# A change to a kernel

A Trainium2 kernel in raw Bass. Each change is traced through the code before it is run; then its result is given, and at the end why.

## The inputs

From the reference program:

~~~python
kernel_name = 'mk_vit_tower_d1_tok_img768_r4_baa32f'
~~~

The reference program's inputs, by name, type and shape:

~~~text
x: float32 [128, 3, 64, 64]
L0_tok_W: float32 [192, 768]
L0_tok_b: float32 [192]
L0_attn_W_attn: float32 [192, 576]
L0_attn_b_attn: float32 [576]
L0_attn_W_proj: float32 [192, 192]
L0_attn_b_proj: float32 [192]
L0_ffn_norm_scale: float32 [192]
L0_ffn_gate_w: float32 [16, 192]
L0_ffn_gate_b: float32 [16]
L0_ffn_mlp1_w: float32 [16, 768, 192]
L0_ffn_mlp1_b: float32 [16, 768]
L0_ffn_mlp2_w: float32 [16, 192, 384]
L0_ffn_mlp2_b: float32 [16, 192]
~~~

## The kernel

This version passes the check below. Parts that the changes do not touch are left out, as marked.

~~~python
import math
from contextlib import ExitStack
import numpy as np
import concourse.bass as bass
from concourse import mybir
ALU = mybir.AluOpType
ACT = mybir.ActivationFunctionType
AX_X = mybir.AxisListType.X
F32 = mybir.dt.float32
BF16 = mybir.dt.bfloat16
I32 = mybir.dt.int32
U32 = mybir.dt.uint32
P = 128
TOKENS = 2048
TILES = TOKENS // P
SEQ = 16
IMGS = P // SEQ
DIM = 192
HALF = DIM // 2
PATCH = 768
PCH = PATCH // P
HEADS, HD = 12, 16
HH = HEADS // 2
EXPERTS, TOPK = 16, 4
# ... lines 25 to 28 left out
NEG = -1e30
REGION = TOKENS + P
SPARE = EXPERTS * REGION
# ... lines 32 to 39 stand in the diff
V_N = DIM + HD
STAGES = 7
R_STAGES = 3
R_PAIRS = (SLOTS + 1) // 2
REST, LIN = INNER, 2 * INNER
LOADS_E = 7
GLU_B, LIN_B = 3 * INNER, 3 * INNER + ICH
W1_N = 3 * INNER + 2 * ICH
SILU_LIMIT = ALPHA * LIMIT / (1.0 + math.exp(-ALPHA * LIMIT))
# ... lines 49 to 55 stand in the diff
C_N = _at
def shape_constants():
    c = np.zeros((P, C_N), np.float32)
    def put(name, value):
        a, b = C_COLS[name]
        c[:, a:b] = value
    p = np.arange(P)
    inv = (1.0 / np.float32(10000.0) ** (np.arange(0, HD, 2, dtype=np.float32) / np.float32(HD))).astype(np.float32)
    angle = ((p % SEQ).astype(np.float32)[:, None] * inv[None, :]).astype(np.float32)
    put("ident", np.eye(P))
    put("cos", np.repeat(np.cos(angle), 2, axis=1))
    put("sin", np.repeat(np.sin(angle), 2, axis=1) * np.tile([-1.0, 1.0], HD // 2))
    put("head", (p[:, None] // HD) == np.arange(HH)[None, :])
    put("odd", (p[:, None] // SEQ % 2) == np.arange(2)[None, :])
    put("own", ((p[:, None] // SEQ % 2) == np.arange(2)[None, :]) * HD ** -0.5)
    put("causal", np.where(np.arange(SEQ)[None, :] > (p % SEQ)[:, None], NEG, 0.0))
    put("expert", np.arange(EXPERTS)[None, :])
    put("region", np.arange(EXPERTS)[None, :] * REGION)
# ... lines 74 to 79 stand in the diff
    put("owed", 16 * ((p[:, None] - 1) // 2))
    return c
def build(nc, x, consts, w_tok, b_tok, w_qkv, b_qkv, w_proj, nscale, w_gate, b_gate,
          w1, b1, w2, b2, out):
    routed = nc.dram_tensor("routed_rows", (SPARE + P, ROW), F32, kind="Internal").ap()
    with ExitStack() as ctx:
        def sb(name, shape, dt=F32):
            return ctx.enter_context(nc.sbuf_tensor(name, shape, dt))
        def bank(name):
            return ctx.enter_context(nc.psum_tensor(name, [P, 512], F32))
        def sem(name):
            return ctx.enter_context(nc.semaphore(name))
        banks = [bank(f"bank{i}") for i in range(8)]
        cst = sb("cst", [P, C_N])
        def const(name, rows=P):
            a, b = C_COLS[name]
            return cst[0:rows, a:b]
        ident = const("ident")
# ... lines 98 to 105 left out
        btok_bc = sb("btok_bc", [P, DIM])
        nscale_bc = sb("nscale_bc", [P, DIM])
        power = sb("power", [P, 1])
# ... lines 109 to 115 stand in the diff
        x_sb = [sb(f"x_sb{i}", [P, PCH, P]) for i in range(2)]
        stats1, mv1, ve1, rstd1 = sb("stats1", [P, 6]), sb("mv1", [P, 2]), sb("ve1", [P, 1]), sb("rstd1", [P, 1])
        xn = sb("xn", [P, DIM])
# ... lines 119 to 137 left out
        packet = [sb(f"packet{i}", [P, ROW]) for i in range(2)]
        tT = sb("tT", [HALF + 1, 2, P])
        top_v, top_i, top_f = sb("top_v", [P, 8]), sb("top_i", [P, 8], U32), sb("top_f", [P, TOPK])
# ... lines 141 to 147 left out
        chosen = sb("chosen", [P, EXPERTS], BF16)
        chosen_before = sb("chosen_before", [P, EXPERTS], BF16)
# ... lines 150 to 162 stand in the diff
        NY = 4
        rows = [wtok_sb[:].rearrange("p c d -> p (c d)")[:, ROW * i:ROW * (i + 1)] for i in range(5)]
        rows += [wproj_sb[:].rearrange("p c d -> p (c d)")[:, ROW * i:ROW * (i + 1)] for i in range(2)]
        rows += [pT[:].rearrange("p h q -> p (h q)")[:, 0:ROW], p_pair[:].rearrange("p h i k -> p (h i k)")[:, 0:ROW]]
        rows += [a[:, 0:ROW] for a in (rope_c, rope_s, qk)]
        rows += [x_sb[i][:, 4:6, :].rearrange("p c t -> p (c t)")[:, 0:ROW] for i in range(2)]
        rows += [k_spread_all[:, i].rearrange("p i a -> p (i a)")[:, INNER:INNER + ROW] for i in range(2)]
# ... lines 170 to 175 stand in the diff
        y_out = [x_sb[b // 2][:, 2 * (b % 2):2 * (b % 2) + 2, :].rearrange("p c t -> p (c t)")[:, 0:DIM]
                 for b in range(NY)]
        ps_e, ps_cT = banks[0][:, 0:DIM], banks[0][0:EXPERTS, 256:256 + P]
        ps_qk = banks[1][:, 0:2 * DIM]
        def turned(b, a, rows=HALF):
            return banks[b][0:rows, a:a + 2 * P].rearrange("p (c t) -> p c t", c=2)
        ps_yT = banks[2][:, 0:YCH * P].rearrange("p (c t) -> p c t", c=YCH)
        ps_r, ps_cnt = banks[2][:, 384:384 + EXPERTS], banks[2][:, 416:416 + EXPERTS]
        ps_qT, ps_b = turned(3, 0), banks[3][:, 256:256 + DIM]
        ps_kT, ps_g = turned(4, 0), banks[4][:, 256:256 + EXPERTS]
# ... lines 186 to 192 stand in the diff
        ps_yo = [banks[6][:, 0:DIM], banks[7][:, 0:DIM]]
        consts_in, wtok_in, wqkv_in, wsmall_in = sem("consts_in"), sem("wtok_in"), sem("wqkv_in"), sem("wsmall_in")
# ... lines 195 to 201 stand in the diff
                 "p_spread_ready pv_done yT_ready proj_done h1_ready stats2_ready mv2_ready "
                 "ve2_ready rstd2_ready x2_ready base_ready ssq_ready msq_ready rms_ready t_row_ready t_turned packed "
                 "tT_ready gated top_v_ready top_i_ready top_f_ready top_d_ready top_e_ready einv_ready top_w_ready "
                 "onehot_ready onehot_w_ready comb_ready weights_ready token_ready chosen_ready ranked comb_turned "
                 "combT_ready b2_done base_full place_ready onehot_r_ready row_f_ready row_i_ready "
# ... lines 207 to 218 stand in the diff
            if not (isinstance(count, int) and count <= 0):
                eng.wait_ge(semaphore, count)
        def rows_out(t, buf):
            return (t - buf) * 8 * TOPK
        def alone(eng):
            eng.nop(nofuse=True)
# ... lines 225 to 228 left out
        def pipeline(eng, stages, tiles, step, unroll, looped=None):
            first = -(-stages // unroll) * unroll
            last = first + ((looped or tiles) - first) // unroll * unroll
# ... lines 232 to 236 left out
            with eng.Fori(first, last - unroll + 1, unroll) as n0:
                for u in range(unroll):
                    step(lambda k: n0 + (u - k), lambda k, back=0: n0 + (u - k + 1 - back), u)
            for n in range(last, tiles + stages - 1):
                written_out(n)
        def owed_to(j, buf):
            if isinstance(j, int):
                return 16 * (j // 2 + 1) if j >= 0 else 0
            return (j - buf % 2) * 8 + 16
        def slots_of(pair, n):
            if pair is None:
# ... lines 248 to 259 stand in the diff
            sp.dma_start(x_sb[0][:], x[0]).then_inc(x_in[0], 16)
            sp.dma_start(wtok_sb[:], w_tok).then_inc(wtok_in, 16)
            sp.dma_start(cst[:], consts).then_inc(consts_in, 16)
            sp.dma_start(btok_bc[:], b_tok.to_broadcast([P, DIM])).then_inc(wsmall_in, 16)
            sp.dma_start(wqkv_sb[0:HALF], w_qkv).then_inc(wqkv_in, 16)
            sp.dma_start(wqkv_sb[HALF:HALF + 1, 1, :], b_qkv).then_inc(wqkv_in, 16)
            sp.dma_start(wproj_sb[:], w_proj).then_inc(wsmall_in, 16)
            sp.dma_start(nscale_bc[:], nscale.to_broadcast([P, DIM])).then_inc(wsmall_in, 16)
            sp.dma_start(wgate_sb[0:HALF], w_gate).then_inc(wsmall_in, 16)
            sp.dma_start(wgate_sb[HALF:HALF + 1, 1, :], b_gate).then_inc(wsmall_in, 16)
            sp.dma_start(b2_sb[:], b2).then_inc(wsmall_in, 16)
            sp.dma_start(b1_sb[:], b1[0].rearrange("e (c p) -> (e c) p", p=P)).then_inc(wsmall_in, 16)
            def load_x(t, buf):
                wait(sp, s["embedded"], t - 1)
                sp.dma_start(x_sb[buf][:], x[bass.ds(t, 1)].rearrange("a p c t -> (a p) c t")
                             ).then_inc(x_in[buf], 16)
            def load_expert(e):
                one = bass.ds(e, 1)
                half, third = P // 2, P - HALF
                for to, col, c, at, rows_n, a, n in (
# ... lines 280 to 282 left out
                    sp.dma_start(w1_sb[to:to + rows_n, one, col:col + n], w1[at:at + rows_n, c, one, a:a + n]
                                 ).then_inc(experts_in, 16)
                sp.dma_start(w2_sb[:, bass.ds(e, 1)], w2[:, bass.ds(e, 1)]).then_inc(experts_in, 16)
            def store_base(t):
                wait(sp, s["base_full"], t + 1)
                sp.dma_start(out[bass.ds(t * P, P), :], base[:, bass.ds(t, 1), :].rearrange("p a d -> p (a d)")
                             ).then_inc(base_out, 16)
# ... lines 290 to 294 left out
            with sp.Fori(8, TILES - 1, 2) as t0:
                for u in range(2):
                    load_x(t0 + u, u)
# ... lines 298 to 313 stand in the diff
            def load_rows(j, buf):
                wait(sp, added[buf % 2], owed_to(j - NX, buf))
                alone(sp)
                at = sp.value_load(table_i[0:1, 1, bass.ds(j, 1)], min_val=0, max_val=SPARE)
                sp.dma_start(rows[buf], routed[bass.ds(at, P), :]).then_inc(rows_in[buf], 16)
            for j in range(NX):
                load_rows(j, j)
            with sp.Fori(NX, SLOTS // NX * NX - NX + 1, NX) as j0:
                for u in range(NX):
                    load_rows(j0 + u, u)
            for j in range(SLOTS // NX * NX, SLOTS):
                load_rows(j, j % NX)
            for i in range(2):
                sp.wait_ge(added[i], 16 * ((SLOTS + 1 - i) // 2))
            sp.wait_ge(base_out, 16 * TILES)
        @block.tensor
        def _(pe):
            mm, turn = nc.tensor.matmul, nc.tensor.transpose
            def bank_free(*owed):
                for name, count in owed:
                    wait(pe, s[name], count)
            def embed(t, buf, loads):
                pe.wait_ge(x_in[buf], loads)
                for c in range(PCH):
                    last = mm(ps_e, x_sb[buf][:, c, :], wtok_sb[:, c, :], start=(c == 0), stop=(c == PCH - 1))
                last.then_inc(s["embedded"], 1)
            def turn_halves(t, dst, src, ready, done):
                pe.wait_ge(s[ready], t + 1)
                for c in range(2):
                    last = turn(dst[:, c, :], src[:, c * HALF:(c + 1) * HALF], ident)
                last.then_inc(s[done], 1)
            def rank(t):
# ... lines 346 to 348 left out
                mm(ps_r, ones_bf[:], chosen_before[:], start=False, stop=True).then_inc(s["ranked"], 1)
            def turn_weights(t):
                pe.wait_ge(s["comb_ready"], t + 1)
                turn(ps_cT, comb[:], ident).then_inc(s["comb_turned"], 1)
            def qk_product(t):
                pe.wait_ge(s["xnT_ready"], t + 1)
                mm(ps_qk, xnT[0:HALF, 0, :], wqkv_sb[0:HALF, 0, 0:2 * DIM], start=True, stop=False)
                mm(ps_qk, xnT[:, 1, :], wqkv_sb[:, 1, 0:2 * DIM], start=False, stop=True).then_inc(s["qk_done"], 1)
            def v_product(t):
                mm(ps_v, xnT[0:HALF, 0, :], wqkv_sb[0:HALF, 0, 2 * DIM:], start=True, stop=False)
                mm(ps_v, xnT[:, 1, :], wqkv_sb[:, 1, 2 * DIM:], start=False, stop=True).then_inc(s["v_done"], 1)
            def scores(t):
# ... lines 361 to 363 left out
                for c in range(2):
                    for j in range(PAIRS):
                        a = j * GROUP
                        last = mm(ps_s[a:a + GROUP, c * n:(c + 1) * n], qT[:, c, a:a + GROUP],
                                  k_spread[:, c, j].rearrange("p h i k -> p (h i k)"), start=True, stop=True)
                last.then_inc(s["scores_done"], 1)
            def project(t):
                pe.wait_ge(s["yT_ready"], t + 1)
                for c in range(YCH):
                    last = mm(ps_p, yT[:, c, :], wproj_sb[:, c, :], start=(c == 0), stop=(c == YCH - 1))
                last.then_inc(s["proj_done"], 1)
            def gate(t):
                pe.wait_ge(s["tT_ready"], t + 1)
                mm(ps_g, tT[0:HALF, 0, :], wgate_sb[0:HALF, 0, :], start=True, stop=False)
                mm(ps_g, tT[:, 1, :], wgate_sb[:, 1, :], start=False, stop=True).then_inc(s["gated"], 1)
            def experts_bias(t):
                pe.wait_ge(s["combT_ready"], t + 1)
                mm(ps_b, combT[:], b2_sb[:], start=True, stop=True).then_inc(s["b2_done"], 1)
            def values(t, buf):
                pe.wait_ge(s["p_spread_ready"], t + 1)
                for h in range(HEADS):
                    g, c = h % (P // GROUP), h // (P // GROUP)
                    last = mm(ps_yT[g * GROUP:(g + 1) * GROUP, c, :], v_sb[:, buf, h * HD:(h + 2) * HD],
                              p_spread[:, h, :], start=True, stop=True)
                last.then_inc(s["pv_done"], 1)
            pe.wait_ge(wtok_in, 16)
            def step(tile, seen, n):
# ... lines 391 to 395 left out
                if isinstance(tile(0), int) and tile(0) == 0:
# ... lines 397 to 399 left out
                    pe.wait_ge(setup_pool, 3)
                    pe.wait_ge(setup_act, 2)
                    pe.wait_ge(setup_dve, 2)
# ... lines 403 to 413 left out
                if tile(6) is not None:
                    bank_free(("place_ready", seen(6, 1)), ("yT_ready", seen(3, 1)))
                    rank(tile(6))
                    if isinstance(tile(6), int) and tile(6) == TILES - 1:
                        mm(ps_cnt, ones_bf[:], chosen[:], start=True, stop=False)
                        mm(ps_cnt, ones_bf[:], chosen_before[:], start=False, stop=True).then_inc(counted, 1)
# ... lines 420 to 431 left out
                if tile(2) is not None:
                    bank_free(("sc1_ready", seen(2, 1)))
# ... lines 434 to 437 left out
                if tile(6) is not None:
                    bank_free(("base_full", seen(6, 1)), ("qT_ready", seen(2)))
                    experts_bias(tile(6))
                if tile(1) is not None:
# ... lines 442 to 458 stand in the diff
                wait(pe, r["rT_ready"], j - 1)
                for c in range(2):
                    a = c * (DIM - P)
                    last = turn(ps_rT[buf % 2][:, c, :], rows[buf][:, a:a + P], ident)
                last.then_inc(r["rows_turned"], 1)
            def first_layer(j, buf, whole_first):
# ... lines 465 to 470 left out
                def whole(start):
                    for part, dst in enumerate(parts):
                        for c in range(ICH):
                            a = part * LIN + c * P
                            last = mm(dst[:, c * P:(c + 1) * P], w[:, a:a + P], t[:, part, :],
                                      start=(start and c == 0), stop=(not start and c == ICH - 1))
                    return last
                def rest(start):
                    for c in range(ICH):
                        for part, dst in enumerate(parts):
                            k = half * (1 - part)
                            last = mm(dst[:, c * P:(c + 1) * P], w[k:k + half, REST + c * P:REST + (c + 1) * P],
# ... lines 483 to 487 left out
                last = order[1](False)
                last.then_inc(r["first_done"], 1)
            def second_layer(j, buf, expert):
                pe.wait_ge(r["act_ready"], j + 1)
                wait(pe, r["y_out_ready"], j - 1)
                for c in range(ICH):
                    last = mm(ps_yo[buf % 2], act_sb[buf % 4][:, c, :],
                              w2_sb[:, bass.ds(expert, 1), c, :].rearrange("p a f -> p (a f)"),
                              start=(c == 0), stop=(c == ICH - 1))
                last.then_inc(r["experts_done"], 1)
# ... lines 498 to 509 left out
        def _(act):
            def copy(dst, src):
                return nc.scalar.activation(dst, src, ACT.Copy)
            for tile_T in (xnT, tT):
                act.wait_ge(setup_pool, 1)
                copy(tile_T[HALF:HALF + 1, 1, :], ones_bf[HALF:HALF + 1, :]).then_inc(setup_act, 1)
# ... lines 516 to 519 left out
            def spread_keys(t):
                act.wait_ge(s["k_turned"], t + 1)
                wait(act, s["scores_done"], t)
                for h in range(HH):
                    last = nc.scalar.activation(
                        k_spread[:, :, :, h], ps_kT.rearrange("p c (j i k) -> p c j i k", j=PAIRS, i=2),
                        ACT.Copy, scale=const("head", HALF)[:, h:h + 1])
                last.then_inc(s["k_spread_ready"], 1)
            def spread_probs(t):
                act.wait_ge(s["pT_ready"], t + 1)
                wait(act, s["pv_done"], t)
                for j in range(PAIRS):
                    a = j * GROUP
                    last = copy(p_spread[a:a + GROUP, :, a:a + GROUP], pT[a:a + GROUP])
                last.then_inc(s["p_spread_ready"], 1)
            def step(tile, seen, n):
# ... lines 536 to 570 left out
                if tile(1) is not None:
                    t = tile(1)
                    act.wait_ge(s["v_done"], t + 1)
# ... lines 574 to 580 stand in the diff
            act.wait_ge(experts_in, 16 * LOADS_E * EXPERTS)
            def gate(j, buf):
                b = buf % 2
                act.wait_ge(r["first_done"], j + 1)
                wait(act, r["act_ready"], j - 1)
                for c in range(ICH):
                    a = c * P
                    last = nc.scalar.activation(gate_act[b][:, a:a + P], ps_glu[b][:, a:a + P], ACT.Silu,
                                                bias=w1_now[b][:, GLU_B + c:GLU_B + c + 1], scale=ALPHA)
                last.then_inc(r["gate_ready"], 1)
            def copy_w1(j, buf, expert):
# ... lines 592 to 594 left out
                copy(w1_now[buf % 2][:], w1_sb[:, bass.ds(expert, 1), :].rearrange("p a f -> p (a f)")
# ... lines 596 to 599 left out
            def note_weight(j, buf, expert):
                wait(act, r["y_out_ready"], j - NX + 1)
                nc.scalar.activation(row_w[:, buf:buf + 1], rows[buf][:, bass.ds(expert + W_AT, 1)], ACT.Copy,
                                     scale=1.0 / ALPHA).then_inc(r["noted"], 1)
            def r_step(pair, seen, n):
                new, old = slots_of(pair(0), n), slots_of(pair(1), n - 1)
                experts = [act.value_load(table_i[0:1, 0, bass.ds(j, 1)], min_val=0, max_val=EXPERTS - 1)
# ... lines 607 to 619 left out
            pipeline(act, R_STAGES, R_PAIRS, r_step, NX // 2, SLOTS // 2)
        @block.vector
        def _(dve):
            V = nc.vector
            V.memset(chosen_before[:], 0.0).then_inc(s["chosen_before_ready"], 1)
            dve.wait_ge(consts_in, 16)
# ... lines 626 to 632 stand in the diff
            phk = [P, HEADS, SEQ]
            def h0_of(t):
                return h0[:, bass.ds(t, 1), :].rearrange("p a d -> p (a d)")
            def embed_add(t):
                dve.wait_ge(s["embedded"], t + 1)
                V.tensor_tensor(h0_of(t), ps_e, btok_bc[:], ALU.add).then_inc(s["h0_ready"], 1)
# ... lines 639 to 646 left out
            def norm(t):
                dve.wait_ge(s["rstd1_ready"], t + 1)
                wait(dve, s["xn_turned"], t)
                V.tensor_scalar(xn[:], h0_of(t), mv1[:, 0:1], rstd1[:], ALU.subtract, ALU.mult
                                ).then_inc(s["xn_ready"], 1)
            def rope_products(t):
# ... lines 653 to 660 left out
                V.tensor_tensor(rope_s[:].rearrange("p (h f u) -> p h f u", h=2 * HEADS, u=2),
                                view[:, :, :, ::-1], sin, ALU.mult).then_inc(s["rope_s_ready"], 1)
            def rope_add(t):
                dve.wait_ge(s["rope_s_ready"], t + 1)
                wait(dve, s["k_turned"], t)
                V.tensor_tensor(qk[:], rope_c[:], rope_s[:], ALU.add).then_inc(s["qk_ready"], 1)
# ... lines 667 to 672 left out
            def score_second(t):
                of_pair = ps_s.rearrange("p (h i k) -> p h i k", h=HEADS, i=2)
                dve.wait_ge(s["half_s_ready"], t + 1)
                V.scalar_tensor_tensor(sc1[:], of_pair[:, :, 1], const("own")[:, 1:2], half_s[:], ALU.mult, ALU.add
                                       ).then_inc(s["sc1_ready"], 1)
            def score_max(t):
                dve.wait_ge(s["sc1_ready"], t + 1)
                V.tensor_reduce(rmax[:], sc1[:], AX_X, ALU.max).then_inc(s["rmax_ready"], 1)
# ... lines 681 to 685 left out
            def prob_sum(t):
                dve.wait_ge(s["prob_ready"], t + 1)
                V.tensor_reduce(rsum[:], prob[:], AX_X, ALU.add).then_inc(s["rsum_ready"], 1)
# ... lines 689 to 702 left out
            def attn_add(t):
                dve.wait_ge(s["proj_done"], t + 1)
                wait(dve, s["base_ready"], t)
                V.tensor_tensor(h1[:], ps_p, h0_of(t), ALU.add).then_inc(s["h1_ready"], 1)
# ... lines 707 to 742 left out
                V.tensor_tensor(onehot[:], const("expert").unsqueeze(1).to_broadcast(pke),
                                top_f[:].unsqueeze(2).to_broadcast(pke), ALU.is_equal
                                ).then_inc(s["onehot_ready"], 1)
            def choose_experts(t):
# ... lines 747 to 750 left out
                with nc.allow_low_precision("counts of zero or one are exact"):
                    V.tensor_reduce(chosen[:], onehot[:].rearrange("p k e -> p e k"), AX_X, ALU.add
                                    ).then_inc(s["chosen_ready"], 1)
            def top_weights(t):
                dve.wait_ge(s["einv_ready"], t + 1)
                V.tensor_scalar(top_w[:], top_e[:], einv[:], None, ALU.mult).then_inc(s["top_w_ready"], 1)
            def weigh_experts(t):
                dve.wait_ge(s["top_w_ready"], t + 1)
                V.tensor_tensor(onehot_w[:], onehot[:], top_w[:].unsqueeze(2).to_broadcast(pke), ALU.mult
                                ).then_inc(s["onehot_w_ready"], 1)
            def combine(t):
                dve.wait_ge(s["onehot_w_ready"], t + 1)
                wait(dve, s["comb_turned"], t)
                V.tensor_reduce(comb[:], onehot_w[:].rearrange("p k e -> p e k"), AX_X, ALU.add
                                ).then_inc(s["comb_ready"], 1)
            def fill_packet(t, buf):
                dve.wait_ge(s["comb_ready"], t + 1)
                wait(dve, scattered[buf], rows_out(t, buf))
                V.tensor_copy(packet[buf][:, W_AT:W_AT + EXPERTS], comb[:]).then_inc(s["weights_ready"], 1)
                V.tensor_copy(packet[buf][:, ID_AT:ID_AT + 1].bitcast(I32), token_i[:, bass.ds(t, 1)]
# ... lines 771 to 776 stand in the diff
            def place_chosen(t):
                dve.wait_ge(s["place_ready"], t + 1)
                V.tensor_tensor(onehot_r[:], onehot[:], place[:].unsqueeze(1).to_broadcast(pke), ALU.mult
                                ).then_inc(s["onehot_r_ready"], 1)
            def place_sum(t):
                dve.wait_ge(s["onehot_r_ready"], t + 1)
                V.tensor_reduce(row_f[:], onehot_r[:], AX_X, ALU.add).then_inc(s["row_f_ready"], 1)
# ... lines 784 to 787 left out
            def add_bias(t):
                dve.wait_ge(s["b2_done"], t + 1)
                dve.wait_ge(s["base_ready"], t + 1)
                bt = base[:, bass.ds(t, 1), :].rearrange("p a d -> p (a d)")
                V.tensor_tensor(bt, bt, ps_b, ALU.add).then_inc(s["base_full"], 1)
            def step(tile, seen, n):
                def at(stage, work, *buf):
                    if tile(stage) is not None:
                        work(tile(stage), *buf)
# ... lines 797 to 799 left out
                at(6, choose_experts)
                at(6, top_weights)
# ... lines 802 to 810 stand in the diff
                at(0, embed_stats)
                at(6, fill_packet, par6)
# ... lines 813 to 827 left out
                at(5, top_index)
                at(5, top_float)
# ... lines 830 to 867 stand in the diff
                wait(dve, r["act_ready"], j - 1)
                V.tensor_tensor(lin[b].rearrange("p (c t) -> p c t", c=ICH),
                                ps_lin[b][:, 0:INNER].rearrange("p (c t) -> p c t", c=ICH),
                                w1_now[b][:, LIN_B:LIN_B + ICH].unsqueeze(2).to_broadcast([P, ICH, P]), ALU.add
# ... lines 872 to 875 left out
            def product(j, buf):
# ... lines 877 to 879 left out
                wait(dve, r["experts_done"], j - 3)
                V.scalar_tensor_tensor(act_sb[buf % 4].rearrange("p c t -> p (c t)"), gate_act[b], SILU_LIMIT, lin[b],
                                       ALU.min, ALU.mult).then_inc(r["act_ready"], 1)
            def weigh(j, buf):
# ... lines 884 to 889 stand in the diff
                for at in slots_of(pair(1), n - 1):
                    linear(*at)
# ... lines 892 to 894 left out
            pipeline(dve, R_STAGES, R_PAIRS, r_step, NX // 2, SLOTS // 2)
        @block.gpsimd
# ... lines 897 to 903 stand in the diff
            G.memset(v_sb[:, :, DIM + 1:V_N], 0.0)
            G.memset(v_sb[:, :, DIM:DIM + 1], 1.0)
            G.memset(power[:], -0.5)
            G.memset(ones_f[:], 1.0).then_inc(setup_pool, 1)
            pool.wait_ge(setup_pool, 3)
            def inverse_root(t, var, scale, ready, tmp, tmp_ready, dst, free, dst_ready):
                pool.wait_ge(s[ready], t + 1)
                alone(pool)
                G.tensor_scalar(tmp[:], var, scale, EPS, ALU.mult, ALU.add).then_inc(s[tmp_ready], 1)
                pool.wait_ge(s[tmp_ready], t + 1)
                wait(pool, s[free], t)
                G.tensor_tensor(dst[:], tmp[:], power[:], ALU.pow).then_inc(s[dst_ready], 1)
            def scatter(t, buf):
# ... lines 917 to 921 left out
                for k in range(TOPK):
                    G.indirect_dma_start(out=routed, out_offset=bass.IndirectOffsetOnAxis(ap=row_i[buf][:, k:k + 1].bitcast(U32), axis=0),
# ... lines 924 to 928 left out
            def normalise(t):
                pool.wait_ge(s["rinv_ready"], t + 1)
                wait(pool, s["pT_ready"], t)
                for i in range(2):
                    G.tensor_tensor(p_pair[:, :, i], prob[:], rinv_own[:, i].unsqueeze(2).to_broadcast(
                        [P, HEADS, SEQ]), ALU.mult).then_inc(s["p_pair_ready"], 1)
            def step(tile, seen, n):
# ... lines 936 to 947 left out
                                 "rms_ready")
                    residual(tile(4))
# ... lines 950 to 962 stand in the diff
                    if isinstance(j, int) and j < 3:
                        wait(pool, added[(b - 1) % 2], owed_to(j - 1, b - 1))
                        alone(pool)
                    else:
                        owed = pool.value_load(table_i[0:1, 2, bass.ds(j, 1)], min_val=16, max_val=16 * SLOTS)
# ... lines 968 to 974 stand in the diff
           L0_ffn_norm_scale, L0_ffn_gate_w, L0_ffn_gate_b, L0_ffn_mlp1_w, L0_ffn_mlp1_b, L0_ffn_mlp2_w,
           L0_ffn_mlp2_b):
    import concourse.bacc as bacc
    from concourse.bass_utils import run_bass_kernel_spmd
    def lay(a, *shape):
        return np.ascontiguousarray(a).reshape(shape)
    def halves(w):
        return np.ascontiguousarray(np.asarray(w).reshape(2, HALF, -1).transpose(1, 0, 2))
    x = np.asarray(x)
    side, w = 4, 16
    patches = x.reshape(TILES, IMGS, 3, side, w, side, w).transpose(0, 4, 6, 2, 1, 3, 5)
    patches = patches.reshape(TILES, PCH, P, P).transpose(0, 2, 1, 3)
    w_tok = np.asarray(L0_tok_W).T.reshape(PCH, P, DIM).transpose(1, 0, 2)
    w1 = np.asarray(L0_ffn_mlp1_w).reshape(EXPERTS, INNER, 2, 2, HALF).transpose(4, 3, 0, 2, 1)
    b1 = np.asarray(L0_ffn_mlp1_b).reshape(1, EXPERTS, INNER, 2).transpose(0, 1, 3, 2)
    w2 = np.asarray(L0_ffn_mlp2_w).reshape(EXPERTS, DIM, ICH, P).transpose(3, 0, 2, 1)
    w_proj = np.zeros((P // GROUP, GROUP, YCH, DIM), np.float32)
    w_proj[:, 0:HD] = np.asarray(L0_attn_W_proj).reshape(YCH, P // GROUP, HD, DIM).transpose(1, 2, 0, 3)
    w_proj[-1, HD, -1] = np.asarray(L0_attn_b_proj)
# ... lines 994 to 1011 left out
    args = [nc.dram_tensor(n, a.shape, F32, kind="ExternalInput").ap() for n, a in arrays.items()]
# ... lines 1013 to 1016 left out
~~~

## The check

Each version is built for the chip and then run in the instruction-level simulator with its race detector on. The run must end, and the outputs must be finite and agree with the reference within bounds. A version can fail by a data race, a semaphore race, a deadlock, NaN or inf, wrong values, a read of memory that it has not written, or a refusal by the build. The simulator fills memory that was never written with NaN and refuses most reads of bytes that still belong to an earlier tile. The race detector takes semaphore waits and drains, with what follows from them, as order. Queue order serves between TensorE's matmuls and transposes, except in the row-tile case below; on another engine it does not order a compute instruction's write after an earlier compute instruction's read, whatever the distance. It also counts as data races, when nothing orders them, two engines on one PSUM bank and 32-partition quadrant, reads included; two matmuls from different row tiles of one tiling mode into one bank and quadrant; and two Pool instructions in which different Q7 cores both read or both write the same 16 partitions, the cores being counted from each operand's start partition. A wait on an engine's compute instruction covers its earlier compute instructions. Most reads of SBUF or PSUM bytes last written under another tensor's name are refused, padding included.

## Change 1, to the kernel above

~~~diff
--- before.py
+++ after.py
@@ -32,8 +32,7 @@
 SLOTS = TOKENS * TOPK // P + EXPERTS - 1
 ROW = 212
 W_AT, ID_AT = DIM, DIM + EXPERTS
-PAD_SPLIT = (0, 8, 14, 16)
-TABLE_STEPS = 16
+TABLE_STEPS = 22
 GROUP = 32
 PAIRS = P // GROUP
 YCH = HEADS // (P // GROUP)
@@ -49,7 +48,7 @@
 C_COLS = {}
 _at = 0
 for _name, _n in (("ident", P), ("cos", HD), ("sin", HD), ("head", HH), ("odd", 2), ("own", 2), ("causal", SEQ),
-                  ("expert", EXPERTS), ("region", EXPERTS), ("grow", EXPERTS), ("tile", 1), ("next", 1), ("pad", 1),
+                  ("expert", EXPERTS), ("region", EXPERTS), ("grow", EXPERTS), ("tile", 1), ("next", 1), ("past", 1), ("row", 1), ("pad", 1),
                   ("before", P), ("token", TILES), ("owed", 1)):
     C_COLS[_name] = (_at, _at + _n)
     _at += _n
@@ -74,6 +73,8 @@
     put("grow", REGION)
     put("tile", SLOTS - 1 - p[:, None])
     put("next", SLOTS - p[:, None])
+    put("past", -P * (SLOTS - 1 - p[:, None]))
+    put("row", p[:, None])
     put("pad", TOKENS + p[:, None])
     put("before", p[:, None] < p[None, :])
     put("token", p[:, None] + P * np.arange(TILES)[None, :])
@@ -109,7 +110,7 @@
         ones_bf = sb("ones_bf", [P, P], BF16)
         before_bf = sb("before_bf", [P, P], BF16)
         token_i = sb("token_i", [P, TILES], I32)
-        pad_row = sb("pad_row", [P, ROW])
+        zero_row = sb("zero_row", [P, DIM])
         h0 = sb("h0", [P, TILES, DIM])
         base = h0
         v_sb = sb("v_sb", [P, 2, 2 * DIM])
@@ -150,13 +151,14 @@
         place = sb("place", [P, EXPERTS])
         row_f = sb("row_f", [P, TOPK])
         row_i = [sb(f"row_i{i}", [P, TOPK], I32) for i in range(2)]
-        cnt = sb("cnt", [P, EXPERTS])
+        cnt = sb("cnt", [P, EXPERTS + 1])
         cnt_i, cnt_i2 = sb("cnt_i", [P, EXPERTS], I32), sb("cnt_i2", [P, EXPERTS], I32)
-        fill_i = sb("fill_i", [1, EXPERTS], I32)
         ntile, tend = sb("ntile", [P, EXPERTS]), sb("tend", [P, EXPERTS])
         passed, jump, jumped = sb("passed", [P, EXPERTS]), sb("jump", [P, EXPERTS]), sb("jumped", [P, EXPERTS])
-        of_tile = sb("of_tile", [P, 6])
+        of_tile = sb("of_tile", [P, 10])
         ends_at = sb("ends_at", [P, EXPERTS])
+        fewer, left, lefts = sb("fewer", [P, EXPERTS]), sb("left", [P, EXPERTS]), sb("lefts", [P, EXPERTS])
+        pad_to = sb("pad_to", [P, SLOTS], I32)
         table_i = sb("table_i", [1, 3, SLOTS], I32)
         ones_f = sb("ones_f", [P, EXPERTS])
         NX = 16
@@ -170,6 +172,7 @@
         rT = [sb(f"rT{i}", [P, 2, P]) for i in range(2)]
         w1_now = [sb(f"w1_now{i}", [P, W1_N]) for i in range(2)]
         row_w = sb("row_w", [P, NX])
+        row_to = sb("row_to", [P, 4], I32)
         gate_act = [k_spread_all[:, b].rearrange("p i a -> p (i a)")[:, 0:INNER] for b in range(2)]
         lin = [v_sb[:, b, 0:INNER] for b in range(2)]
         act_sb = [p_spread[:, ICH * b:ICH * (b + 1), :] for b in range(4)]
@@ -186,7 +189,7 @@
         ps_v, ps_p = banks[5][:, 0:DIM], banks[5][:, 256:256 + DIM]
         ps_xT, ps_tT = turned(6, 0), turned(6, 256)
         ps_s = banks[7][:, 0:HEADS * GROUP]
-        ps_tab = banks[3][0:1, 0:3 * SLOTS]
+        ps_tab, ps_valid = banks[7][0:1, 0:3 * SLOTS], banks[7][:, 256:256 + SLOTS]
         ps_b1 = banks[4][:, 0:2 * ICH * EXPERTS]
         ps_glu, ps_lin = [banks[0], banks[1]], [banks[2], banks[3]]
         ps_rT = [turned(4, 0, P), turned(5, 0, P)]
@@ -195,7 +198,7 @@
         x_in = [sem("x_in0"), sem("x_in1")]
         experts_in, base_out, dump_out = sem("experts_in"), sem("base_out"), sem("dump_out")
         b1_turned = sem("b1_turned")
-        setup_pool, setup_dve, setup_act, pad_done = sem("setup_pool"), sem("setup_dve"), sem("setup_act"), sem("pad_done")
+        setup_pool, setup_dve, setup_act = sem("setup_pool"), sem("setup_dve"), sem("setup_act")
         names = ("embedded h0_ready stats1_ready mv1_ready ve1_ready rstd1_ready xn_ready xn_turned xnT_ready "
                  "qk_done v_done rope_c_ready rope_s_ready qk_ready v_ready q_turned k_turned qT_ready k_spread_ready scores_done "
                  "half_s_ready sc1_ready rmax_ready sc2_ready prob_ready rsum_ready rinv_done rinv_ready p_pair_ready pT_ready "
@@ -207,12 +210,11 @@
                  "chosen_before_ready").split()
         s = {n: sem(n) for n in names}
         scattered = [sem("scattered0"), sem("scattered1")]
-        counted, table_step, fill_ready, table_turned, table_ready, spare_out = (
-            sem(n) for n in ("counted", "table_step", "fill_ready", "table_turned", "table_ready", "spare_out"))
-        pads_out = [sem(f"pads_out{i}") for i in range(3)]
+        counted, table_step, table_turned, pad_to_ready, table_ready = (
+            sem(n) for n in ("counted", "table_step", "table_turned", "pad_to_ready", "table_ready"))
         rows_in = [sem(f"rows_in{i}") for i in range(NX)]
         r_names = ("rows_turned rT_ready w1_ready noted first_done gate_ready lin_ready clip_ready act_ready "
-                   "experts_done y_out_ready").split()
+                   "experts_done row_to_ready y_out_ready").split()
         r = {n: sem("r_" + n) for n in r_names}
         added = [sem("r_added0"), sem("r_added1")]
         def wait(eng, semaphore, count):
@@ -248,12 +250,6 @@
                 return []
             whole = not isinstance(pair, int) or 2 * pair + 1 < SLOTS
             return [(2 * pair + i, (2 * n + i) % NX) for i in range(2 if whole else 1)]
-        def pad_regions(eng, i):
-            eng.wait_ge(fill_ready, 1)
-            with eng.Fori(PAD_SPLIT[i], PAD_SPLIT[i + 1] - 1, 2) as e0:
-                for u in range(2):
-                    at = eng.value_load(fill_i[0:1, bass.ds(e0 + u, 1)], min_val=0, max_val=SPARE - P)
-                    eng.dma_start(routed[bass.ds(at, P), :], pad_row[:]).then_inc(pads_out[i], 16)
         block = ctx.enter_context(nc.Block())
         @block.sync
         def _(sp):
@@ -298,16 +294,10 @@
                     load_expert(t0 + (u - 1))
                     store_base(t0 + (u - 8))
             load_expert(TILES - 1)
-            sp.wait_ge(pad_done, 1)
-            sp.dma_start(routed[SPARE:SPARE + P, :], pad_row[:]).then_inc(spare_out, 16)
-            sp.dma_start(out[TOKENS:TOKENS + P, :], pad_row[:, 0:DIM]).then_inc(dump_out, 16)
-            with sp.Fori(TILES - 8, TILES - 1) as t:
+            sp.wait_ge(setup_pool, 3)
+            sp.dma_start(out[TOKENS:TOKENS + P, :], zero_row[:]).then_inc(dump_out, 16)
+            with sp.Fori(TILES - 8, TILES) as t:
                 store_base(t)
-            pad_regions(sp, 0)
-            store_base(TILES - 1)
-            sp.wait_ge(spare_out, 16)
-            for i in range(3):
-                sp.wait_ge(pads_out[i], 16 * (PAD_SPLIT[i + 1] - PAD_SPLIT[i]))
             for buf in range(2):
                 sp.wait_ge(scattered[buf], 16 * TOPK * TILES // 2)
             sp.wait_ge(table_ready, 1)
@@ -442,17 +432,19 @@
                     bank_free(("v_ready", seen(1, 1)), ("h1_ready", seen(4)))
                     v_product(tile(1))
             unrolled(STAGES, TILES, step)
-            pe.wait_ge(s["base_full"], TILES)
+            pe.wait_ge(s["sc1_ready"], TILES)
             pe.wait_ge(table_step, TABLE_STEPS)
             for i in range(3):
-                last = mm(ps_tab[:, i * SLOTS:(i + 1) * SLOTS], of_tile[0:SLOTS, i:i + 1], ident[0:SLOTS, 0:SLOTS],
-                          start=True, stop=True)
-            last.then_inc(table_turned, 1)
+                mm(ps_tab[:, i * SLOTS:(i + 1) * SLOTS], of_tile[0:SLOTS, i:i + 1], ident[0:SLOTS, 0:SLOTS],
+                   start=True, stop=True)
+            mm(ps_valid, of_tile[0:SLOTS, 3:4].to_broadcast([SLOTS, P]), ident[0:SLOTS, 0:SLOTS],
+               start=True, stop=True).then_inc(table_turned, 1)
             pe.wait_ge(s["top_i_ready"], TILES)
             turn(ps_b1, b1_sb[:], ident[0:2 * ICH * EXPERTS, 0:2 * ICH * EXPERTS]).then_inc(b1_turned, 1)
             pe.wait_ge(table_ready, 1)
             pe.wait_ge(experts_in, 16 * LOADS_E * EXPERTS)
             pe.wait_ge(s["base_full"], TILES)
+            pe.wait_ge(pad_to_ready, 1)
             pe.wait_ge(s["row_i_ready"], TILES)
             def turn_rows(j, buf, count):
                 pe.wait_ge(rows_in[buf], count)
@@ -574,7 +566,6 @@
                     wait(act, s["pv_done"], t - 1)
                     copy(v_sb[:, (n - 1) % 2, 0:DIM], ps_v).then_inc(s["v_ready"], 1)
             unrolled(STAGES, TILES, step)
-            pad_regions(act, 1)
             nc.scalar.activation(x2sq[:, 0:1], power[:], ACT.Silu)
             act.wait_ge(table_ready, 1)
             act.wait_ge(setup_dve, 4)
@@ -626,7 +617,6 @@
             V.tensor_copy(before_bf[:], const("before")).then_inc(setup_dve, 1)
             V.tensor_copy(token_i[:], const("token")).then_inc(setup_dve, 1)
             dve.wait_ge(setup_pool, 2)
-            V.tensor_copy(pad_row[:, ID_AT:ID_AT + 1].bitcast(I32), const("pad")).then_inc(pad_done, 1)
             dve.wait_ge(setup_pool, 3)
             dve.wait_ge(wsmall_in, 16 * 7)
             pke = [P, TOPK, EXPERTS]
@@ -771,6 +761,8 @@
                               ).then_inc(s["token_ready"], 1)
             def place_all(t):
                 dve.wait_ge(s["ranked"], t + 1)
+                if isinstance(t, int) and t == TILES - 1:
+                    dve.wait_ge(counted, 1)
                 V.tensor_tensor(place[:], ps_r, const("region"), ALU.add).then_inc(s["place_ready"], 1)
                 V.tensor_tensor(chosen_before[:], chosen_before[:], chosen[:], ALU.add
                                 ).then_inc(s["chosen_before_ready"], 1)
@@ -802,9 +794,6 @@
                 at(3, prob_inverse)
                 at(3, prob_inverse_own)
                 at(6, weigh_experts)
-                if isinstance(tile(6), int) and tile(6) == TILES - 1:
-                    dve.wait_ge(counted, 1)
-                    V.tensor_tensor(fill_i[:], ps_cnt[0:1, :], const("region", 1), ALU.add).then_inc(fill_ready, 1)
                 at(5, norm3, par5)
                 at(6, combine)
                 at(0, embed_add)
@@ -830,38 +819,51 @@
                 at(2, score_max)
                 at(2, score_minus_max)
                 at(1, rope_add)
-                at(6, add_bias)
+                if n < TILES + STAGES - 2:
+                    at(6, add_bias)
             unrolled(STAGES, TILES, step)
             made = [0]
-            def then_wait(instruction):
-                instruction.then_inc(table_step, 1)
+            def tab(needs, op, *args):
+                if needs:
+                    dve.wait_ge(table_step, needs)
+                op(*args).then_inc(table_step, 1)
                 made[0] += 1
-                dve.wait_ge(table_step, made[0])
-            then_wait(V.tensor_scalar(cnt_i[:], ps_cnt, float(P - 1), None, ALU.add))
-            then_wait(V.tensor_scalar(cnt_i2[:], cnt_i[:], P.bit_length() - 1, None, ALU.logical_shift_right))
-            then_wait(V.tensor_copy(ntile[:], cnt_i2[:]))
-            then_wait(V.tensor_tensor_scan(tend[:], ones_f[:], ntile[:], 0.0, ALU.mult, ALU.add))
-            then_wait(V.tensor_scalar(jump[:], ntile[:], -float(P), float(REGION), ALU.mult, ALU.add))
-            then_wait(V.tensor_scalar(passed[:], tend[:], const("tile"), None, ALU.is_le))
-            then_wait(V.tensor_tensor(jumped[:], passed[:], jump[:], ALU.mult))
-            then_wait(V.tensor_reduce(of_tile[:, 2:3], passed[:], AX_X, ALU.add))
-            then_wait(V.tensor_reduce(of_tile[:, 3:4], jumped[:], AX_X, ALU.add))
-            then_wait(V.tensor_scalar(of_tile[:, 0:1], of_tile[:, 2:3], float(EXPERTS - 1), None, ALU.min))
-            then_wait(V.scalar_tensor_tensor(of_tile[:, 4:5], const("tile"), float(P), of_tile[:, 3:4],
-                                             ALU.mult, ALU.add))
-            then_wait(V.tensor_scalar(of_tile[:, 1:2], of_tile[:, 4:5], float(SPARE), None, ALU.min))
-            then_wait(V.tensor_scalar(ends_at[:], tend[:], const("next"), None, ALU.is_equal))
-            then_wait(V.tensor_reduce(of_tile[:, 3:4], ends_at[:], AX_X, ALU.max))
-            then_wait(V.tensor_tensor(of_tile[:, 5:6], of_tile[:, 3:4], passed[:, EXPERTS - 1:EXPERTS], ALU.max))
-            then_wait(V.scalar_tensor_tensor(of_tile[:, 2:3], of_tile[:, 5:6], 16.0, const("owed"), ALU.mult, ALU.add))
+            column = [of_tile[:, i:i + 1] for i in range(10)]
+            dve.wait_ge(counted, 1)
+            tab(0, V.tensor_scalar, cnt_i[:], ps_cnt, float(P - 1), None, ALU.add)
+            tab(0, V.tensor_copy, cnt[:, 0:EXPERTS], ps_cnt)
+            tab(1, V.tensor_scalar, cnt_i2[:], cnt_i[:], P.bit_length() - 1, None, ALU.logical_shift_right)
+            tab(2, V.tensor_tensor, fewer[:], cnt[:, 1:EXPERTS + 1], cnt[:, 0:EXPERTS], ALU.subtract)
+            tab(3, V.tensor_copy, ntile[:], cnt_i2[:])
+            tab(5, V.tensor_tensor_scan, tend[:], ones_f[:], ntile[:], 0.0, ALU.mult, ALU.add)
+            tab(5, V.tensor_scalar, jump[:], ntile[:], -float(P), float(REGION), ALU.mult, ALU.add)
+            tab(5, V.scalar_tensor_tensor, left[:], ntile[:], float(P), fewer[:], ALU.mult, ALU.add)
+            tab(6, V.tensor_scalar, passed[:], tend[:], const("tile"), None, ALU.is_le)
+            tab(6, V.tensor_scalar, ends_at[:], tend[:], const("next"), None, ALU.is_equal)
+            tab(9, V.tensor_tensor, jumped[:], passed[:], jump[:], ALU.mult)
+            tab(9, V.tensor_tensor, lefts[:], passed[:], left[:], ALU.mult)
+            tab(9, V.tensor_reduce, column[4], passed[:], AX_X, ALU.add)
+            tab(11, V.tensor_reduce, column[5], jumped[:], AX_X, ALU.add)
+            tab(12, V.tensor_reduce, column[6], lefts[:], AX_X, ALU.add)
+            tab(10, V.tensor_reduce, column[7], ends_at[:], AX_X, ALU.max)
+            tab(13, V.tensor_scalar, column[0], column[4], float(EXPERTS - 1), None, ALU.min)
+            tab(14, V.scalar_tensor_tensor, column[8], const("tile"), float(P), column[5], ALU.mult, ALU.add)
+            tab(15, V.scalar_tensor_tensor, column[3], column[6], cnt[:, 0:1], const("past"), ALU.add, ALU.add)
+            tab(16, V.tensor_tensor, column[9], column[7], passed[:, EXPERTS - 1:EXPERTS], ALU.max)
+            tab(18, V.tensor_scalar, column[1], column[8], float(SPARE), None, ALU.min)
+            tab(20, V.scalar_tensor_tensor, column[2], column[9], 16.0, const("owed"), ALU.mult, ALU.add)
             assert made[0] == TABLE_STEPS
+            add_bias(TILES - 1)
+            dve.wait_ge(table_turned, 1)
+            V.tensor_copy(table_i[:].rearrange("p a j -> p (a j)"), ps_tab).then_inc(table_ready, 1)
+            V.tensor_scalar(pad_to[:], ps_valid, const("row"), const("pad"), ALU.is_le, ALU.mult
+                            ).then_inc(pad_to_ready, 1)
             dve.wait_ge(b1_turned, 1)
             b1_now = ps_b1.rearrange("p (e g c) -> p e g c", e=EXPERTS, g=2)
             V.tensor_scalar(w1_sb[:, :, GLU_B:GLU_B + ICH], b1_now[:, :, 0], ALPHA, None, ALU.mult).then_inc(setup_dve, 1)
             V.tensor_scalar(w1_sb[:, :, LIN_B:LIN_B + ICH], b1_now[:, :, 1], 1.0, None, ALU.add).then_inc(setup_dve, 1)
-            dve.wait_ge(table_turned, 1)
-            V.tensor_copy(table_i[:].rearrange("p a j -> p (a j)"), ps_tab).then_inc(table_ready, 1)
             dve.wait_ge(table_ready, 1)
+            dve.wait_ge(pad_to_ready, 1)
             def linear(j, buf):
                 b = buf % 2
                 dve.wait_ge(r["first_done"], j + 1)
@@ -884,6 +886,9 @@
                 dve.wait_ge(r["experts_done"], j + 1)
                 wait(dve, added[buf % 2], owed_to(j - NY, buf))
                 dve.wait_ge(r["noted"], j + 1)
+                V.scalar_tensor_tensor(row_to[:, buf % NY:buf % NY + 1], rows[buf][:, ID_AT:ID_AT + 1].bitcast(I32),
+                                       float(TOKENS - 1), pad_to[:, bass.ds(j, 1)], ALU.min, ALU.max
+                                       ).then_inc(r["row_to_ready"], 1)
                 V.tensor_scalar(y_out[buf % NY], ps_yo[buf % 2], row_w[:, buf:buf + 1], None, ALU.mult
                                 ).then_inc(r["y_out_ready"], 1)
             def r_step(pair, seen, n):
@@ -897,7 +902,8 @@
         def _(pool):
             G = nc.gpsimd
             G.memset(ones_bf[:], 1.0).then_inc(setup_pool, 1)
-            G.memset(pad_row[:], 0.0).then_inc(setup_pool, 1)
+            G.memset(zero_row[:], 0.0).then_inc(setup_pool, 1)
+            G.memset(cnt[:, EXPERTS:EXPERTS + 1], 0.0)
             for buf in packet:
                 G.memset(buf[:], 0.0)
             G.memset(p_spread[:], 0.0)
@@ -950,13 +956,13 @@
                 if tile(6) is not None and tile(2) is None:
                     scatter(tile(6), (n - 6) % 2)
             unrolled(STAGES, TILES, step)
-            pad_regions(pool, 2)
             pool.wait_ge(base_out, 16 * TILES)
             pool.wait_ge(dump_out, 16)
             pool.wait_ge(table_ready, 1)
             def r_step(tile, seen, n):
                 if tile(2) is not None:
                     j, b = tile(2), (n - 2) % NX
+                    pool.wait_ge(r["row_to_ready"], j + 1)
                     pool.wait_ge(r["y_out_ready"], j + 1)
                     wait(pool, added[b % 2], owed_to(j - 2, b))
                     alone(pool)
@@ -968,7 +974,7 @@
                         pool.wait_ge(added[(b - 1) % 2], owed)
                         alone(pool)
                     G.indirect_dma_start(out=out, out_offset=bass.IndirectOffsetOnAxis(
-                        ap=rows[b][:, ID_AT:ID_AT + 1].bitcast(U32), axis=0),
+                        ap=row_to[:, b % NY:b % NY + 1].bitcast(U32), axis=0),
                         in_=y_out[b % NY], in_offset=None, compute_op=ALU.add).then_inc(added[b % 2], 16)
             pipeline(pool, R_STAGES, SLOTS, r_step, NX)
 def kernel(x, L0_tok_W, L0_tok_b, L0_attn_W_attn, L0_attn_b_attn, L0_attn_W_proj, L0_attn_b_proj,
~~~

### Trace

1. The hunks in order.
 - Constants: `PAD_SPLIT` goes, `TABLE_STEPS` becomes 22, and columns "past" and "row" join `C_COLS`.
 - Buffers: `pad_row` becomes `zero_row` [P, DIM]. `cnt` grows to 17 columns and `of_tile` to 10. `fewer`, `left`, `lefts`, `pad_to` and `row_to` are new; `fill_i` goes.
 - PSUM: `ps_tab` moves from bank 3 to bank 7, and `ps_valid` takes bank 7 columns 256 to 334.
 - Semaphores: `pad_done`, `fill_ready`, `spare_out` and `pads_out` go; `pad_to_ready` and `row_to_ready` arrive.
 - `pad_regions` and its SP, ACT and Pool calls go, as does the store of `pad_row` into `routed[SPARE:SPARE + P]`.
 - PE: the table products wait for `sc1_ready` and gain a fourth product.
 - DVE: the table chain is rewritten, `add_bias(15)` moves after it, and `weigh` computes `row_to`.
 - Pool: the scatter-add takes its offsets from `row_to`.

2. Table chain. Each `tab(needs, ...)` must wait for its producers.
 - Order: 1 `cnt_i`, 2 `cnt`, 3 `cnt_i2`, 4 `fewer`, 5 `ntile`, 6 `tend`, 7 `jump`, 8 `left`, 9 `passed`, 10 `ends_at`, 11 `jumped`, 12 `lefts`, 13 to 16 columns 4, 5, 6, 7, 17 column 0, 18 column 8, 19 column 3, 20 column 9, 21 column 1, 22 column 2.
 - `lefts` waits for 9, which covers `left` at 8. Column 3 waits for 15, covering column 6 and `cnt`. Column 9 waits for 16; column 1 for 18; column 2 for 20.
 - There are 22 calls, equal to `TABLE_STEPS`, so PE's `pe.wait_ge(table_step, TABLE_STEPS)` is met.

3. Is `cnt[:, 16]` written before `fewer` reads it? Pool issues `G.memset(cnt[:, EXPERTS:EXPERTS + 1], 0.0)` before the `ones_f` memset, whose increment brings `setup_pool` to 3. DVE has `dve.wait_ge(setup_pool, 3)`, which covers the earlier memset.

4. Do the valid counts come out right? For slot j of expert e, `lefts` sums 128·ntile + cnt[next] − cnt over the passed experts. With `cnt[:, 0:1]` and "past" = −128·j this gives 128·tend[e−1] + cnt[e] − 128·j. For 300 rows starting at tile 5, slot 7 gives 640 + 300 − 896 = 44 valid rows. Once all experts have passed, `cnt[16]` = 0 makes the value at most 0. The "tile" constant is 78 − p, so column n of every table uses the same reversed order. `pad_to` is (valid ≤ row)·(2048 + row): zero on a live row, a dump row otherwise.

5. Banks. Bank 7 last held `ps_s`, whose last reader increments `sc1_ready`; PE waits for 16 of these. The table reads by DVE follow `table_turned`, on the last of the four products. `ps_yo[1]`, also bank 7, comes after PE's waits for `table_ready` and `pad_to_ready`. Bank 2 holds `ps_r` and `ps_cnt`; the last `place_all` now waits for `counted`, so its read does not meet the count products. Bank 3 is read by `add_bias(15)`, and PE waits for `base_full` at 16 before its routed work. No bank conflict appears.

6. Does delaying `add_bias(15)` close a cycle? The DVE table chain needs only `counted`. `b2_done` is issued in PE's own stage loop, before PE waits for `table_step`. SP's last `store_base` waits for `base_full` 16, which DVE reaches unaided. SP then waits for `scattered` and `table_ready`, neither of which needs SP. No cycle.

7. `row_to` reuse. Slot j writes column j mod 4 after `wait(dve, added[buf % 2], owed_to(j - NY, buf))`, so the add of slot j−4 that read the column has completed. Pool waits for `row_to_ready` at j+1 before the add. Offsets: a live id, say 1500, gives min(1500, 2047) = 1500, then max with 0 = 1500. On a pad row, any id not above 2047 or clipped to it is raised to 2048 + p. The offset is in range whatever the stale bits.

8. The removed pads. SLOTS = 2048·4/128 + 15 = 79, or 10112 rows loaded, while the scatters write 2048·4 = 8192 rows. At least 1920 loaded row reads must therefore come from rows that no token fills. Formerly `routed[bass.ds(at, P), :]` received `pad_row` after each region's count, and `routed[SPARE:SPARE + P, :]` received it too. Does anything else write them? `routed` is `kind="Internal"`; among the printed lines only `indirect_dma_start(out=routed, ...)` in `scatter` now writes it, at the places of chosen rows. Some lines of `scatter` are left out, but its offsets are `row_i`, the chosen rows.

9. Following those rows. `sp.dma_start(rows[buf], routed[bass.ds(at, P), :])` still loads all 128 rows. A partial slot, such as 44 live rows, brings 84 unwritten ones; a slot past the last expert has `column[1]` clipped to SPARE and reads 128 unwritten rows. Unwritten memory holds NaN, so this load reads NaN features and a NaN weight.

10. Does a mask remove the NaN before arithmetic? `turn(ps_rT[buf % 2][:, c, :], rows[buf][:, a:a + P], ident)` consumes the features unmasked. `note_weight` copies the NaN weight into `row_w`. `weigh` multiplies `ps_yo` by `row_w`, giving NaN in `y_out`. Only the destination is masked, by `row_to`.

11. Could the NaN stay harmless? If the transpose is pure movement, the first layer keeps tokens in output columns and the second keeps them in rows, so live tokens stay clean. Even then the pad rows of `y_out` are NaN and are added into `out[2048 + p]`, whose zeros from `zero_row` do not survive. If the transpose behaves as its stated form `in.T @ identity`, 0·NaN would spoil live tokens in mixed tiles as well. The Trainium skill states that form in its TensorE page, but does not say how NaN passes. On either reading NaN arises on the way.

12. Remaining places. `zero_row` is read by SP after `setup_pool` 3, past its memset. SP's Fori(8, 16) stores the same tiles as before. The int32 read of the id column mixes with `pad_to` int32 at values small enough for fp32 to hold exactly.

13. Weighing. Ordering, banks, waits and table arithmetic hold. The certain fault, on every schedule and input, is the loading of at least 1920 row reads of `routed` that nothing writes; the fill is NaN. It could be named as a read of unwritten memory, but what such memory delivers is NaN, so the forecast is NaN on the way.

Verdict before the run: it produces NaN or inf (chance of passing: 14 in 100).

### Result

The version produced NaN or inf.

~~~text
NonfiniteError: routed_rows has 27136 nan elements, 100%
~~~

## Trying a fix

Steps 8 and 9 found it: 27136 is 128 rows of 212, so one `routed` load was 100% unwritten. Each loadable row needs a finite value before the scatters. Zeroing `routed` early needs no counts; masking `rows` afterwards would leave the read itself unmended.

~~~diff
--- before.py
+++ after.py
@@ -111,5 +111,5 @@
         before_bf = sb("before_bf", [P, P], BF16)
         token_i = sb("token_i", [P, TILES], I32)
-        zero_row = sb("zero_row", [P, DIM])
+        zero_row = sb("zero_row", [P, ROW])
         h0 = sb("h0", [P, TILES, DIM])
         base = h0
@@ -213,4 +213,5 @@
         counted, table_step, table_turned, pad_to_ready, table_ready = (
             sem(n) for n in ("counted", "table_step", "table_turned", "pad_to_ready", "table_ready"))
+        zeroed, zero_total = sem("zeroed"), 16 * (SPARE // P + 1)
         rows_in = [sem(f"rows_in{i}") for i in range(NX)]
         r_names = ("rows_turned rT_ready w1_ready noted first_done gate_ready lin_ready clip_ready act_ready "
@@ -266,4 +267,7 @@
             sp.dma_start(b2_sb[:], b2).then_inc(wsmall_in, 16)
             sp.dma_start(b1_sb[:], b1[0].rearrange("e (c p) -> (e c) p", p=P)).then_inc(wsmall_in, 16)
+            sp.wait_ge(setup_pool, 3)
+            with sp.Fori(0, SPARE // P + 1) as i0:
+                sp.dma_start(routed[bass.ds(i0 * P, P), :], zero_row[:]).then_inc(zeroed, 16)
             def load_x(t, buf):
                 wait(sp, s["embedded"], t - 1)
@@ -296,5 +300,6 @@
             load_expert(TILES - 1)
             sp.wait_ge(setup_pool, 3)
-            sp.dma_start(out[TOKENS:TOKENS + P, :], zero_row[:]).then_inc(dump_out, 16)
+            sp.dma_start(out[TOKENS:TOKENS + P, :], zero_row[:, 0:DIM]).then_inc(dump_out, 16)
+            sp.wait_ge(zeroed, zero_total)
             with sp.Fori(TILES - 8, TILES) as t:
                 store_base(t)
@@ -921,4 +926,5 @@
                 G.tensor_tensor(dst[:], tmp[:], power[:], ALU.pow).then_inc(s[dst_ready], 1)
             def scatter(t, buf):
+                pool.wait_ge(zeroed, zero_total)
                 pool.wait_ge(s["row_i_ready"], t + 1)
                 pool.wait_ge(s["packed"], t + 1)
~~~

All 273 blocks of 128 rows, the one at `SPARE` included, are zeroed before any scatter, and SP waits for them too. Pad rows then carry zero features and weight, and `row_to` still sends them to the dump rows. Pool's setup needs nothing from SP, so no cycle opens. New risks are a semaphore count of 4368, 80 more bytes per partition in `zero_row`, and a later fault in the new table or `row_to` path, which the NaN hid. Chance of passing: 77 in 100.

The patched version failed with a data race.

~~~text
PsumBankConflict: PSUM bank conflict (core 0): PE WRITE(bank4) and the earlier DVE READ(bank4) both use PSUM bank 4, partitions 0-31, and nothing orders them: the earlier instruction is DVE instruction #637 and engine PE is only synchronized with DVE instructions through #635. Two engines may not access one 2048-byte PSUM bank within the same 32-partition quadrant at the same time, reads included and whether or not their bytes overlap (here partitions 0-127 on DVE and 0-127 on PE): the bank is one single-ported RAM per partition and the hardware does not arbitrate. On trn2 the NEFF runs to completion and NRT reports TRAINIUM_NC_ERROR_TYPE_PSUM_COLLISION (NRT_EXEC_COMPLETED_WITH_ERR, code 1004), a colliding read can return corrupted data and a colliding Activation or DVE write is mostly dropped; measured for every pairing of a PE write, an Activation read or write and a DVE read or write in one block, clean across quadrants and across banks. Order the two with a semaphore wait, or put them on different banks. (neuron-cc's scheduler fences such pairs, in a pass concourse does not run; 
~~~

### A second try, on top of the first

The first fault is gone: no NaN is reported, and a bank conflict that it hid now shows; the message is cut at its end. Bank 4 holds `ps_b1`, which DVE reads in the two `V.tensor_scalar` lines for GLU_B and LIN_B, and `ps_rT[0]`, which PE writes in `turn_rows`. The change moved the `table_i` copy ahead of those reads, so `table_ready` no longer covers them. `pad_to_ready` reaches only the instruction two before LIN_B's, which fits #635 against the unordered read #637. Step 5 passed over this bank. PE has to wait for both reads: `setup_dve` reaches 4 with the second, the count ACT already awaits. Moving the table copy back would also do, but a wait on PE keeps the new order.

~~~diff
--- before.py
+++ after.py
@@ -451,4 +451,5 @@
             pe.wait_ge(s["base_full"], TILES)
             pe.wait_ge(pad_to_ready, 1)
+            pe.wait_ge(setup_dve, 4)
             pe.wait_ge(s["row_i_ready"], TILES)
             def turn_rows(j, buf, count):
~~~

PE starts the routed work only after both reads of bank 4. No cycle opens: DVE needs `b1_turned` for them, and PE issues that transpose before this wait. Banks 7 and 3 stay covered by `pad_to_ready` and `base_full`. What remains open is the routed phase itself, `row_to` and the dump rows included, which may hide one more ordering or value fault. Chance of passing: 80 in 100.

The patched version passed the check.

The pass confirms that zeroing `routed` and the wait for `setup_dve` at 4 together clear both reported faults; neither was run alone to a pass, and the patched version was not run on a chip. It cures them and keeps fills that depend on counts out. It adds order: every scatter waits for all 273 blocks, the never-loaded last block of each region included. SP's own wait for `zeroed` adds nothing to its waits for `scattered`. One sentence of the first try is too strict: a row needs a finite value before the load that reads it, not before the scatters, and the old `pad_regions` fills waited for `fill_ready`, after the final counts. A zeroing of all rows has to come before the scatters, since it would otherwise overwrite what they write.

## Why change 1 failed

The rule is the check's: a version can fail by a read of memory that it has not written, and the simulator fills such memory with NaN. The old kernel met it with `pad_regions` and the store of `pad_row` into `routed[SPARE:SPARE + P, :]`; a destination mask acts after the load and replaces neither.

The second fault has its own rule, also the check's and that of the Trainium skill's PSUM page: two engines may not meet in one bank and quadrant unordered.

On a chip the two differ. The PSUM page gives an error status and wrong data for such a collision. Harm from the unwritten rows is unclear: stale rows aim only at dump rows, and whether a stale NaN would reach live tokens through the transpose stays open.

The trace in hindsight. The forecast of NaN was right. Step 8 decided it, and its 10112 − 8192 = 1920 recounts correctly. Step 5's "No bank conflict appears" and step 13's "Ordering, banks, waits" hold are false: bank 4 was left out, and the first try's run showed the race there, which the NaN had hidden. Step 6's "unaided" is too wide, since `add_bias(15)` waits for `b2_done` and `base_ready`, but its "No cycle" holds. Step 8 noted left-out lines of `scatter`; the result settles only that they did not fill the block it reports. The change's run ended at that load, so the path through products and weights in steps 10 and 11 was not observed, and step 11's transpose doubt stays open.

To carry over. When a change drops the writes that padded a DRAM buffer, check that every row of each fixed-size load is still written, the slots past the end first. When a signal moves earlier in a queue, list the accesses it used to cover, PSUM reads included, and check that another wait orders each one that still needs it.
